# A change to a kernel

A Trainium2 kernel in raw Bass. Each change is traced through the code before it is run; then its result is given, and at the end why.

## The inputs

From the reference program:

~~~python
kernel_name = 'mk_seq_preln_d1_jaxref_r4_13ca23'
~~~

The reference program's inputs, by name, type and shape:

~~~text
L0_attn_x: float32 [8, 512, 256]
L0_attn_wq: float32 [256, 256]
L0_attn_wk: float32 [256, 256]
L0_attn_wv: float32 [256, 256]
L0_attn_wo: float32 [256, 256]
L0_attn_wg1: float32 [256, 128]
L0_attn_wg2: float32 [128, 256]
L0_attn_norm_w: float32 [256]
L0_ffn_centroids: float32 [8, 256]
L0_ffn_ln_g: float32 [8, 256]
L0_ffn_ln_b: float32 [8, 256]
L0_ffn_w1: float32 [8, 1024, 256]
L0_ffn_b1: float32 [8, 1024]
L0_ffn_w2: float32 [8, 256, 1024]
L0_ffn_b2: float32 [8, 256]
~~~

## The kernel

This version passes the check below. Parts that the changes do not touch are left out, as marked.

~~~python
from contextlib import ExitStack
from collections import namedtuple
import numpy as np
import concourse.bass as bass
from concourse import mybir
ALU = mybir.AluOpType
ACT = mybir.ActivationFunctionType
F32 = mybir.dt.float32
BF16 = mybir.dt.bfloat16
F32R = mybir.dt.float32r
I32 = mybir.dt.int32
U8 = mybir.dt.uint8
AX_X = mybir.AxisListType.X
P = 128
EPS = 1e-5
Step = namedtuple("Step", "half par of")
def before(s, n):
    v = s.par - n
    return Step(s.half + v // s.of, v % s.of, s.of)
def number(s):
    return s.half * s.of + s.par
def need(eng, sem, per, s, k):
    base = per * s.par + k + 1
    if not isinstance(s.half, int):
        eng.wait_ge(sem, s.half * (s.of * per) + base)
    elif s.of * per * s.half + base > 1:
        eng.wait_ge(sem, s.of * per * s.half + base)
def start_at_one(eng, sems):
    for s in sems:
        eng.sem_inc(s, 1)
def build_program(nc, x, wq, wk, wv, wo, wg1, wg2, norm_w, centroids_t, ln_g, ln_b, w1_t, b1, w2_t, b2, out):
    NSEQ, T, D = x.shape
# ... lines 33 to 35 left out
    TJ = T // P
    DC = D // P
    H = D // P
    NCH = H * TJ
    FC = F // P
    N = NSEQ * T
# ... lines 42 to 44 left out
    LEVELS = 7
    MASKED = 5
    HALF = P // 2
# ... lines 48 to 56 left out
    assert EARLY * T > E * (P - 1) + (NA - 1) * P
    assert D == 2 * P and T == 4 * P and G1 == P and NSEQ % 2 == 0 and E == 8
    rows = nc.dram_tensor("rows_by_expert", (E * REGION, RW), I32, kind="Internal").ap()
    ctx = ExitStack()
    with ctx:
        def sb(name, shape, dt):
            return ctx.enter_context(nc.sbuf_tensor(name, shape, dt))
        def sem(name):
            return ctx.enter_context(nc.semaphore(name))
        w2_sb = sb("w2_sb", [P, E * FC * D], F32)
        PHASE1_AB = 24576
        ARENA = 33808
        arena_at = -(-nc.sbuf_base // 32) * 32
        arena = sb("arena", [P, ARENA], F32)
        assert nc.sbuf_base == arena_at + 4 * ARENA
        class Layout:
            def __init__(self, at, end):
                self.at, self.end = at, end
            def take(self, n):
                self.at += n
                assert self.at <= self.end, (self.at, self.end)
                return arena[:, self.at - n:self.at]
            def take_rounded(self, name, n):
                self.take(n)
                return nc.alloc_sbuf_tensor_at(name, [P, n], F32R, offset=arena_at + 4 * (self.at - n))[:, :]
        lay = Layout(0, PHASE1_AB)
        x_sb = [lay.take(TJ * D) for _ in range(2)]
# ... lines 84 to 90 stand in the diff
            kq[i] = lay.take(2 * H * T)
            decay[i] = lay.take(2 * H * T)
            v_sb[i] = lay.take(TJ * D)
            gate[i] = lay.take(TJ * D)
            attn_t[i] = lay.take(NCH * P)
        take_of(0)
        wq_sb = lay.take(DC * D)
        wk_sb = lay.take(DC * D)
        wv_sb = lay.take(DC * D)
        wg1_sb = lay.take(DC * G1)
        wg2_sb = lay.take(D)
        dead_at = lay.at
        take_of(1)
        k_tok = lay.take((TJ - 1) * D)
        state = lay.take((TJ - 1) * D)
        lay = Layout(PHASE1_AB, ARENA)
        o_sb = lay.take(TJ * D)
# ... lines 108 to 114 stand in the diff
        mask_f = x1[:, 0:LEVELS * 2 * HALF]
        lay3 = Layout(0, dead_at)
        w1_now = [lay3.take(DC * F) for _ in range(SLOTS)]
        gathered = [lay3.take(RW + 2)[:, 0:RW] for _ in range(SLOTS)]
        h_sb = lay3.take(F)
        h_act = lay3.take(F)
        h_at = lay3.at - F
        lay3.at = dead_at - F
        h_low = lay3.take_rounded("h_low", F)
        h_high = nc.alloc_sbuf_tensor_at("h_high", [P, F], F32R, offset=arena_at + 4 * h_at)[:, :]
        lay4 = Layout(dead_at, PHASE1_AB)
        w2_high = [lay4.take_rounded(f"w2_high{i}", FC * D) for i in range(2)]
        w2_low = [lay4.take_rounded(f"w2_low{i}", FC * D) for i in range(2)]
# ... lines 128 to 141 left out
        ge_f = lay2.take(TS * E)
        by_ge = lay2.take(TS * E)
        per_tile = lay2.take(7 * TS)
        k_mix = [sb(f"k_mix{i}", [P, PAIRS * P], F32)[:, :] for i in range(2)]
        b2_sb = arena[:, h_at + F:h_at + F + E * D]
# ... lines 147 to 152 stand in the diff
        xl_t = [over_masks[:, i * DC * P:(i + 1) * DC * P] for i in range(2)]
        y_sb = over_masks[:, 2 * DC * P:2 * DC * P + D]
        norm_col = sb("norm_col", [P, DC], F32)
        cent_sb = sb("cent_sb", [P, DC * E], F32)
        g_col = sb("g_col", [P, E * DC], F32)
        b_col = sb("b_col", [P, E * DC], F32)
        b1_col = sb("b1_col", [P, E * FC], F32)
        aff = sb("aff", [P, TJ * E], F32)
        iota_e = sb("iota_e", [P, E], F32)
        iota_t = sb("iota_t", [P, TS], F32)
        iota_p = sb("iota_p", [P, 1], F32)
        minus_half = sb("minus_half", [P, 2 * TJ], F32)
        tile_expert = sb("tile_expert", [P, TS], I32)
        take_idx = sb("take_idx", [P, TS], I32)
        put_of = sb("put_of", [P, TS], I32)
        skip = sb("skip", [P, TS], F32)
        aff_best = sb("aff_best", [P, TJ], F32)
        stat = {n: sb(f"{n}_stat", [P, TJ, 6], F32) for n in "xou"}
        mom = {n: sb(f"{n}_mom", [P, TJ, 2], F32) for n in "xou"}
        var_eps = {n: sb(f"{n}_vareps", [P, (2 if n == "u" else 1) * TJ], F32) for n in "xou"}
        rstd = {n: sb(f"{n}_rstd", [P, (2 if n == "u" else 1) * TJ], F32) for n in "xou"}
        shift = {n: sb(f"{n}_shift", [P, (2 if n == "u" else 1) * TJ], F32) for n in "xou"}
        neg_mean = {n: sb(f"{n}_neg_mean", [P, TJ], F32) for n in "xou"}
        base_scale = sb("base_scale", [P, TJ], F32)
        bank_a = [ctx.enter_context(nc.psum_tensor(f"bank_a{i}", [P, 512], F32)) for i in range(2)]
# ... lines 178 to 190 left out
        s_const = sem("constants_ready")
# ... lines 192 to 194 left out
        s_stat = {n: sem(f"{n}_stats") for n in "xou"}
        s_mom = {n: sem(f"{n}_moments") for n in "xou"}
# ... lines 197 to 203 left out
        s_xn = sem("xn_ready")
        s_tp = sem("xn_transposed")
        s_xnt = sem("xnt_ready")
        s_kz = sem("kz_done")
        s_k = sem("k_ready")
        s_f = sem("f_ready")
        s_f0 = sem("decay0_ready")
        s_qz = sem("qz_done")
        s_qs = sem("q_sigmoid_ready")
        s_q = sem("q_ready")
        s_g1z = sem("g1z_done")
        s_g1 = sem("g1_ready")
        s_vz = sem("vz_done")
        s_v = sem("v_ready")
        s_gz = sem("gatez_done")
        s_gate = sem("gate_ready")
# ... lines 220 to 225 stand in the diff
        s_up = sem("level_update")
        s_mix = sem("keys_mixed")
        s_pick = sem("level_picked")
        s_wide = sem("wide_levels_picked")
        s_k7 = sem("k_transposed")
        s_kt = sem("k_tok_ready")
        s_kv = sem("kv_done")
        s_state = sem("state_ready")
        s_o = sem("o_done")
        s_og = sem("o_gated")
        s_on = sem("on_ready")
        s_ot = sem("on_transposed")
        s_ont = sem("ont_ready")
# ... lines 239 to 241 left out
        s_x1t = sem("x1t_ready")
        s_affz = sem("aff_done")
        s_best = sem("best_ready")
        s_aff = sem("aff_ready")
        s_alpha = sem("alpha_ready")
        s_base = sem("base_ready")
        s_zn = sem("zn_ready")
# ... lines 249 to 258 left out
        s_xl = sem("xl_ready")
        s_h = sem("h_done")
        s_hb = sem("h_biased")
        s_hr = sem("h_ready")
# ... lines 263 to 272 left out
        def tree(buf, l):
            n = H * T
            at = 0 if l == 0 else 2 * n - (2 * n >> l)
            return buf[:, at:at + (n >> l)]
        def factor(buf, h, l, second):
            n = P >> (l + 1)
            return strided(tree(buf, l), h * TJ * 2 * n + 1 - second, [2 * n, TJ], [2, n], [0, 2 ** l])
        def strided(base, at, *dims):
            return bass.AP(base.tensor, base.offset + at, [list(base.ap[0]), *[list(d) for d in dims]])
        K_EVEN, Q_EVEN, Q_ODD, K_ODD = 0, P, 2 * P, 3 * P
        PAIR = 4 * P
# ... lines 284 to 288 left out
        def chunk(buf, h, c, which):
            at = (h * TJ // 2 + c // 2) * PAIR + which[c % 2]
            return buf[:, at:at + P]
# ... lines 292 to 330 left out
        def pipeline(eng, step):
            def at(i):
# ... lines 333 to 335 left out
            for i in range(NSEQ + 1):
                at(i)
# ... lines 338 to 353 left out
        def _(sp):
# ... lines 355 to 364 left out
            for e in range(E):
                w = slice(e * FC * D, (e + 1) * FC * D)
                sp.dma_start(w2_sb[:, w], w2_t[:, w]).then_inc(s_w2, 16)
            def step(a, b, c, nxt):
                ahead = before(nxt, -1) if nxt is not None else None
                if ahead is not None and number(ahead) < NSEQ:
                    need_apart(sp, s_xn, TJ, a, TJ)
                    sp.dma_start(tiles(x_sb[ahead.par]), seq_rows(x_t, ahead)).then_inc(s_x[ahead.par], 16)
# ... lines 373 to 375 left out
                if a is None:
                    need(sp, s_o, 2, c, 2)
                    need(sp, s_og, 2, c, 2)
                    need(sp, s_state, 5, c, 5)
                    need(sp, s_dz, H, b, H)
                    need(sp, s_q0, 1, b, 1)
                    for n in range(SLOTS):
                        fetch_w1(tile(n))
            def fetch_w1(t):
                p = t.par
# ... lines 386 to 396 left out
        def _(pool):
            start_at_one(pool, [*s_ve.values(), *s_neg.values(), *s_rstd.values(), *s_shift.values(), s_sloti, s_tree, s_qk, s_q0, s_bscale])
# ... lines 399 to 408 left out
            own(pool.memset(ones[:, :], 1.0))
# ... lines 410 to 422 left out
            pool.sem_inc(s_const, 1)
            def make_masks():
                pool.memset(mask_f, 1.0).then_inc(s_setup, 1)
                for side in range(2):
                    pool.wait_ge(s_setup, made + 1 + side * 2 * LEVELS)
                    for l in range(LEVELS):
                        h = 2 ** l
                        for odd in range(2):
                            at = (2 * l + odd) * HALF
                            view = mask_f[:, at:at + HALF].rearrange("p (n h) -> p n h", h=h)
# ... lines 433 to 437 left out
                pool.wait_ge(s_setup, made + 1 + 4 * LEVELS)
                pool.sem_inc(s_mask, 1)
            def norm(n, s):
                need_apart(pool, s_mom[n], TJ, s, TJ)
                pool.tensor_scalar(neg_mean[n][:, :], mom[n][:, :, 0], -1.0, None, ALU.mult).then_inc(s_neg[n], 1)
# ... lines 443 to 447 left out
                pool.tensor_tensor(shift[n][:, :], neg_mean[n][:, :], rstd[n][:, :], ALU.mult).then_inc(s_shift[n], 1)
            def double_norm(s):
                need_apart(pool, s_mom["u"], TJ, s, TJ)
                pool.tensor_scalar(neg_mean["u"][:, :], mom["u"][:, :, 0], -1.0, None, ALU.mult).then_inc(s_neg["u"], 1)
                pool.tensor_scalar(var_eps["u"][:, 0:TJ], mom["u"][:, :, 1], EPS, None, ALU.add).then_inc(s_ve["u"], 1)
                pool.tensor_scalar(var_eps["u"][:, TJ:2 * TJ], mom["u"][:, :, 1], 1.0 + EPS, EPS * EPS, ALU.mult,
# ... lines 454 to 458 left out
                pool.tensor_tensor(shift["u"][:, :].rearrange("p (two j) -> p two j", two=2),
                                   neg_mean["u"][:, :].unsqueeze(1).broadcast_to([P, 2, TJ]),
                                   rstd["u"][:, :].rearrange("p (two j) -> p two j", two=2), ALU.mult).then_inc(s_shift["u"], 1)
                pool.tensor_scalar(base_scale[:, :], rstd["u"][:, 0:TJ], 1.0, None, ALU.add).then_inc(s_bscale, 1)
            def scatter_rows(c):
# ... lines 464 to 467 left out
                need_apart(pool, s_zn, TJ, c, TJ)
                need_apart(pool, s_base, TJ, c, TJ)
                need_apart(pool, s_alpha, 1, c, 1)
# ... lines 471 to 474 left out
            def step(a, b, c, nxt):
                if c is not None and b is not None:
                    need(pool, s_on, TJ, c, 0)
                    norm("o", c)
                if c is not None and number(c) > 0:
                    scatter_rows(before(c, 1))
                if a is None:
                    pool.wait_ge(s_idx, 2)
                    need(pool, s_o, 2, c, 2)
                    need(pool, s_state, 5, c, 5)
# ... lines 485 to 491 stand in the diff
                    for l in range(1, LEVELS + 1):
                        if l > 1:
# ... lines 494 to 499 stand in the diff
                    pool.tensor_tensor(split_chunks(qk), split_chunks(q_raw), keys(kq[a.par]), ALU.mult).then_inc(s_qk, 1)
                if c is not None:
                    need(pool, s_zn, TJ, c, 0)
                    need(pool, s_base, TJ, c, 0)
                    need(pool, s_aff, 1, c, 0)
                    double_norm(c)
                if a is None:
                    need(pool, s_on, TJ, b, 0)
                    norm("o", b)
                if nxt is not None:
                    need(pool, s_xn, TJ, nxt, 0)
# ... lines 511 to 518 stand in the diff
                pool.indirect_dma_start(out=gathered[p].bitcast(I32), out_offset=None, in_=rows,
                                        in_offset=bass.IndirectOffsetOnAxis(ap=take_idx[:, n:n + 1], axis=0)).then_inc(s_rows[p], 16)
            def target(n):
                p = n % SLOTS
                pool.wait_ge(s_rows[p], 16 * (n // SLOTS) + 16)
                pool.tensor_scalar(put_of[:, n:n + 1], gathered[p][:, 2 * D + 1:2 * D + 2], skip[:, n:n + 1], None, ALU.add).then_inc(s_put, 1)
# ... lines 525 to 545 left out
                turn(n)
            pool.wait_ge(s_row_out[1], 16 * TJ * (NSEQ - EARLY))
            pool.wait_ge(s_idx, 5)
            for n in range(NA - SLOTS, TILES):
                turn(n)
            for p in range(SLOTS):
# ... lines 552 to 558 stand in the diff
            def copy(dst, src):
                return act.activation(dst, src, ACT.Copy)
            def mix(b, l, h):
                need(act, s_lev, H * LEVELS, b, H * (l - 1) + h + 1 if l > 0 else 0)
                if l == 0:
                    need(act, s_k, H, b, h + 1)
                for odd in range(2):
                    if l > 0:
                        need(act, s_up, 2 * H * LEVELS, b, 2 * (H * (l - 1) + h) + odd + 1)
                    copy(mixed_to(k_mix[l % 2], h, l, odd), mixed_from(kq[b.par], h, l, odd)).then_inc(s_mix, 1)
            def wide_pick(b, l):
                h = 2 ** l
                need(act, s_lev, H * LEVELS, b, H * l + H)
                if l == MASKED:
                    need(act, s_at0, H, b, H)
                for odd in range(2):
                    for n in range(HALF // h):
                        p0 = (2 * n + odd) * h
                        scores = bank_l[l % 2][p0:p0 + h, :].rearrange("p (m two s) -> p m two s", m=PAIRS, two=2)[:, :, odd, n * h:(n + 1) * h]
                        copy(strided(attn_t[b.par][p0:p0 + h, :], (P if odd else h) + n * 2 * h, [2 * P, PAIRS], [1, h]), scores).then_inc(s_wide, 1)
# ... lines 579 to 581 left out
            def x_norm(a):
                need(act, s_shift["x"], 1, a, 1)
                need(act, s_tp, DC, a, 0)
                for j in range(TJ):
                    normed("x", tiles(xn)[:, j], x_sb[a.par], a, j, s_xn)
            def xn_copy(a, i):
# ... lines 588 to 590 left out
                copy(xn_t[:, i * T:(i + 1) * T], bank_a[i][:, :]).then_inc(s_xnt, 1)
            def k_sigmoid(a, h):
# ... lines 593 to 595 left out
                act.activation(keys(kq[a.par], h), split_chunks(bank_a[h][:, :]), ACT.Sigmoid).then_inc(s_k, 1)
            def one_minus_k(a, h):
                if h == 0:
                    need(act, s_up, 2 * H * LEVELS, before(a, 2), 2 * H * LEVELS)
                need(act, s_k, H, a, h + 1)
                act.activation(split_chunks(tree(decay[a.par], 0)[:, h * T:(h + 1) * T]), keys(kq[a.par], h), ACT.Copy,
                               bias=1.0, scale=-1.0).then_inc(s_f, 1)
            def q_sigmoid(a, h):
                need(act, s_qz, H, a, h + 1)
                if h == 0:
                    need(act, s_qk, 1, a, 0)
                    need(act, s_q0, 1, a, 0)
                act.activation(q_raw[:, h * T:(h + 1) * T], bank_a[h][:, :], ACT.Sigmoid).then_inc(s_qs, 1)
            def o_norm(c, j):
                need(act, s_shift["o"], 1, c, 1)
                normed("o", tiles(o_sb)[:, j], o_sb, c, j, s_on)
            def o_copy(c, i):
# ... lines 613 to 618 stand in the diff
                copy(g1_t, bank_a[0][:, :]).then_inc(s_g1, 1)
            def k_tok_copies(b):
                need(act, s_k7, 1, b, 1)
                need(act, s_kv, 2, b, 0)
                copy(k_tok[:, 0:512], bank_b[0][:, :]).then_inc(s_kt, 1)
                copy(k_tok[:, 512:768], bank_b[1][:, 0:256]).then_inc(s_kt, 1)
            def x1_copies(c):
                need(act, s_affz, 1, c, 0)
                for i in range(DC):
                    need(act, s_t2, DC, c, i + 1)
                    copy(x1_t[:, i * T:(i + 1) * T], bank_c[i][:, :]).then_inc(s_x1t, 1)
            def v_copy(a, i):
                if i == 0:
                    need(act, s_o, 2, before(a, 2), 2)
                need(act, s_vz, 2, a, i + 1)
                copy(v_sb[a.par][:, i * 512:(i + 1) * 512], bank_a[1 - i][:, :]).then_inc(s_v, 1)
            def gate_sigmoid(a, i):
                if i == 0:
# ... lines 637 to 642 stand in the diff
                n = number(c)
                copy(tiles(row_sb, RW)[:, :, 2 * D + 1], ids[:, n * TJ:(n + 1) * TJ]).then_inc(s_alpha, 1)
            def rows_of(c):
                need(act, s_shift["u"], 1, c, 1)
                need(act, s_bscale, 1, c, 1)
                n = number(c)
                if n > 0:
                    act.wait_ge(s_row_out[n > EARLY], 16 * TJ * (n - EARLY if n > EARLY else n))
                for j in range(TJ):
                    act.activation(tiles(row_sb, RW)[:, j, 0:D], tiles(x1)[:, j], ACT.Identity,
                                   bias=shift["u"][:, TJ + j:TJ + j + 1],
                                   scale=rstd["u"][:, TJ + j:TJ + j + 1]).then_inc(s_zn, 1)
                    act.activation(tiles(row_sb, RW)[:, j, D:2 * D], tiles(x1)[:, j], ACT.Identity,
                                   bias=shift["u"][:, j:j + 1], scale=base_scale[:, j:j + 1]).then_inc(s_base, 1)
            def step(a, b, c, nxt):
                def of(s, f, *args):
                    if s is not None:
                        f(s, *args)
# ... lines 661 to 684 left out
                    for h in range(H):
                        of(b, mix, l, h)
                of(b, wide_pick, 5)
                of(a, q_sigmoid, 1)
                of(b, wide_pick, 6)
# ... lines 690 to 702 stand in the diff
                if isinstance(t.half, int):
                    act.wait_ge(s_idx, 1 if number(t) < NA else 3)
                e = act.value_load(expert_of(t), min_val=0, max_val=E - 1)
                need(act, s_zt, 1, t, 1)
                need(act, s_h, 2, before(t, 2), 2)
                for i in range(DC):
                    act.activation(xl_t[t.par % 2][:, i * P:(i + 1) * P], bank_b[0][:, i * P:(i + 1) * P], ACT.Identity,
                                   bias=b_col[:, bass.ds(e * DC + i, 1)], scale=g_col[:, bass.ds(e * DC + i, 1)]).then_inc(s_xl, 1)
            def relu(t):
                need(act, s_ye, 1, t, 0)
                for i in range(2):
                    need(act, s_hb, 2, t, i + 1)
                    w = slice(i * F // 2, (i + 1) * F // 2)
                    act.activation((h_high if in_parts(t) else h_act)[:, w], h_sb[:, w], ACT.Relu).then_inc(s_hr, 1)
            def high_part(t):
                e = act.value_load(expert_of(t), min_val=0, max_val=E - 1)
                if isinstance(t.half, int) and number(t) in (NA, NA + 1):
                    need(act, s_o, 2, LAST_SEQ, 2)
                    need(act, s_og, 2, LAST_SEQ, 2)
                need(act, s_ye, 1, before(t, 2), 1)
                copy(w2_high[t.par % 2], w2_of(e)).then_inc(s_whi, 1)
            def turn(t):
                relu(t)
                if exists(before(t, -1)) and in_parts(before(t, -1)):
                    high_part(before(t, -1))
# ... lines 728 to 733 stand in the diff
            need(act, s_pick, 2 * MASKED, LAST_SEQ, 2 * MASKED)
            gains(tile(0))
            gains(tile(1))
            for j in range(TJ):
                o_norm(LAST_SEQ, j)
# ... lines 739 to 753 left out
        def _(pe):
            start_at_one(pe, [s_tp, s_kz, s_qz, s_g1z, s_vz, s_gz, s_dz, s_lev, s_k7, s_kv, s_o, s_ot, s_y, s_t2, s_affz, s_rank, s_zt, s_h, s_ye])
            def level(b, l, h):
                buf = kq[b.par]
                if l == 0:
                    need(pe, s_q0, 1, b, 1)
                need(pe, s_mix, 2 * H * LEVELS, b, 2 * (H * l + h + 1))
                if l <= MASKED + 1:
                    need(pe, s_pick, 2 * MASKED, b, 2 * max(l - 1, 0))
# ... lines 763 to 766 left out
            def transposes(a, i):
                need(pe, s_xn, TJ, a, TJ)
                need(pe, s_at0, H, a, 0)
                for j in range(TJ):
                    m = pe.transpose(bank_a[i][:, j * P:(j + 1) * P], tiles(xn)[:, j, i * P:(i + 1) * P], ident[:, :])
                m.then_inc(s_tp, 1)
            def channels(w, width, h, bank, i):
                return pe.matmul(bank[:, :], w[:, i * width + h * P:i * width + (h + 1) * P], xn_t[:, i * T:(i + 1) * T],
                                 start=(i == 0), stop=(i == DC - 1))
            def k_proj(a, h, i):
                need(pe, s_xnt, DC, a, max(h, i) + 1)
                m = channels(wk_sb, D, h, bank_a[h], i)
                if i == DC - 1:
                    m.then_inc(s_kz, 1)
            def q_proj(a, h, i):
                need(pe, s_k, H, a, h + 1)
                m = channels(wq_sb, D, h, bank_a[h], i)
                if i == DC - 1:
                    m.then_inc(s_qz, 1)
            def g1_proj(a, i):
                need(pe, s_q, H, a, 1)
                m = channels(wg1_sb, G1, 0, bank_a[0], i)
                if i == DC - 1:
                    m.then_inc(s_g1z, 1)
            def v_proj(a, half):
                if half == 0:
                    need(pe, s_q, H, a, 2)
                else:
                    need(pe, s_g1, 1, a, 1)
                for j in range(2):
                    for i in range(DC):
                        t0 = i * T + (2 * half + j) * P
                        m = pe.matmul(bank_a[1 - half][:, j * D:(j + 1) * D], xn_t[:, t0:t0 + P], wv_sb[:, i * D:(i + 1) * D],
                                      start=(i == 0), stop=(i == DC - 1))
                m.then_inc(s_vz, 1)
            def gate_proj(a, half):
                need(pe, s_g1, 1, a, 1)
                need(pe, s_v, 2, a, half + 1)
                for j in range(2):
                    t0 = (2 * half + j) * P
# ... lines 807 to 815 stand in the diff
                for c in range(TJ - 1):
                    for h in range(H):
                        n = c * H + h
                        m = pe.transpose(bank_b[n // 4][:, n % 4 * P:(n % 4 + 1) * P],
                                         chunk(kq[b.par], h, c, KEY), ident[:, :])
                m.then_inc(s_k7, 1)
            def key_values(b):
                need(pe, s_v, 2, b, 2)
                for c in range(TJ - 1):
                    for h in range(H):
                        n = c * H + h
                        if n % 4 == 0:
                            need(pe, s_kt, 2, b, n // 4 + 1)
                        if n == 4:
                            m.then_inc(s_kv, 1)
                        m = pe.matmul(bank_b[n // 4][:, n % 4 * P:(n % 4 + 1) * P], k_tok[:, n * P:(n + 1) * P],
                                      v_sb[b.par][:, n * P:(n + 1) * P], start=True, stop=True)
                m.then_inc(s_kv, 1)
            def outputs(b, half, between=None):
                need(pe, s_pick, 2 * MASKED, b, 2 * MASKED)
                need(pe, s_wide, 6, b, 6)
                need(pe, s_state, 5, b, 5)
                for c in (2 * half, 2 * half + 1):
                    for h in range(H):
                        dst = bank_b[half][:, c % 2 * D + h * P:c % 2 * D + (h + 1) * P]
                        t0 = h * T + c * P
                        if c > 0:
                            n = (c - 1) * H + h
                            pe.matmul(dst, chunk(kq[b.par], h, c, QUERY), state[:, n * P:(n + 1) * P], start=True, stop=False)
                        m = pe.matmul(dst, attn_t[b.par][:, t0:t0 + P], v_sb[b.par][:, c * D + h * P:c * D + (h + 1) * P],
# ... lines 846 to 851 left out
            def o_transposes(c, i):
                if i == 0:
                    need(pe, s_aff, 1, c, 0)
                else:
                    need(pe, s_x1t, DC, c, 0)
                    need(pe, s_slot, 2, c, 0)
                for j in range(TJ):
                    need(pe, s_on, TJ, c, TJ if i else j + 1)
                    m = pe.transpose(bank_c[i][:, j * P:(j + 1) * P], tiles(o_sb)[:, j, i * P:(i + 1) * P], ident[:, :])
                m.then_inc(s_ot, 1)
            def out_proj(c, half, j):
                need(pe, s_ont, DC, c, DC)
                for i in range(DC):
                    t0 = i * T + (2 * half + j) * P
                    m = pe.matmul(bank_c[half][:, j * D:(j + 1) * D], o_t[:, t0:t0 + P], wo_sb[:, i * D:(i + 1) * D],
# ... lines 867 to 875 left out
            def affinity(c, n):
                j, i = n // DC, n % DC
                if n == 0:
                    need(pe, s_x1t, DC, c, DC)
                m = pe.matmul(bank_c[0][:, j * E:(j + 1) * E], x1_t[:, i * T + j * P:i * T + (j + 1) * P],
                              cent_sb[:, i * E:(i + 1) * E], start=(i == 0), stop=(i == DC - 1))
                if n == DC * TJ - 1:
                    m.then_inc(s_affz, 1)
            def ranks(c):
                need(pe, s_route, 6, c, 6)
                need(pe, s_x1t, DC, c, DC)
                if number(c) in (EARLY - 1, NSEQ - 1):
                    pe.matmul(bank_c[1][:, E * TJ:E * (TJ + 1)], ones[:, :], upto5[:, :, TJ], start=True, stop=True).then_inc(s_total, 1)
                pe.matmul(bank_c[1][:, 0:E * TJ], earlier, hot5[:, :, 1:TJ + 1], start=True, stop=False)
                pe.matmul(bank_c[1][:, 0:E * TJ], ones[:, :], upto5[:, :, 0:TJ], start=False, stop=True).then_inc(s_rank, 1)
            def step(a, b, c, nxt):
                def of(s, f, *args):
                    if s is not None:
                        f(s, *args)
                if b is not None and isinstance(b.half, int) and number(b) == 0:
                    pe.wait_ge(s_wo, DC)
                    pe.wait_ge(s_small, 64)
                    for i in range(DC):
                        m = pe.matmul(bank_c[0][:, 0:E], ones[:, :], cent_sb[:, i * E:(i + 1) * E], start=(i == 0), stop=(i == DC - 1))
# ... lines 900 to 955 left out
            def z_transposes(t):
                p = t.par
                pe.wait_ge(s_rows[p], t.half * 16 + 16)
                need(pe, s_xl, DC, t, 0)
# ... lines 960 to 962 left out
            def up(t):
                need(pe, s_xl, DC, t, DC)
                pe.wait_ge(s_w1[t.par], t.half * 16 + 16)
                for k in range(FC):
                    if k % 4 == 0:
                        need(pe, s_hb, 2, before(t, 1), k // 4 + 1)
                    for i in range(DC):
                        m = pe.matmul(bank_a[k // 4][:, k % 4 * P:(k % 4 + 1) * P], w1_now[t.par][:, i * F + k * P:i * F + (k + 1) * P],
                                      xl_t[t.par % 2][:, i * P:(i + 1) * P], start=(i == 0), stop=(i == DC - 1))
                    if k % 4 == 3:
                        m.then_inc(s_h, 1)
            def down(t):
                p = t.par % 2
# ... lines 976 to 979 left out
                for k in range(FC):
                    if k % 4 == 0:
                        need(pe, s_hr, 2, t, k // 4 + 1)
# ... lines 983 to 985 left out
            def down_in_parts(t):
                p = t.par % 2
# ... lines 988 to 990 left out
                for k in range(FC):
                    if k % 4 == 0:
                        need(pe, s_hr, 2, t, k // 4 + 1)
                    h, w = slice(k * P, (k + 1) * P), slice(k * D, (k + 1) * D)
# ... lines 995 to 1002 left out
            def turn(t):
                if exists(before(t, -1)):
                    up(before(t, -1))
                if exists(before(t, -2)):
                    z_transposes(before(t, -2))
                if in_parts(t):
                    down_in_parts(t)
# ... lines 1010 to 1015 stand in the diff
            need(pe, s_og, 2, c, 2)
            z_transposes(tile(0))
            z_transposes(tile(1))
            ranks(LAST_BUT_ONE)
            need(pe, s_at0, H, c, H)
# ... lines 1021 to 1024 left out
            need(pe, s_pick, 2 * MASKED, c, 2 * MASKED)
            need(pe, s_wide, 6, c, 6)
# ... lines 1027 to 1033 left out
            for n in range(DC * TJ):
                affinity(c, n)
            turn(tile(3))
            ranks(c)
            for n in range(4, NA):
                turn(tile(n))
# ... lines 1040 to 1046 stand in the diff
                    dve.bn_stats(stat[n][:, j, :], tiles(src)[:, j]).then_inc(s_stat[n], 1)
            def moments(n, s):
                need(dve, s_shift[n], 1, s, 0)
                for j in range(TJ):
                    need_apart(dve, s_stat[n], TJ, s, j + 1)
                    dve.bn_aggr(mom[n][:, j, :], stat[n][:, j, :]).then_inc(s_mom[n], 1)
# ... lines 1053 to 1055 left out
            def x_stats(a):
                dve.wait_ge(s_x[a.par], a.half * 16 + 16)
                need(dve, s_mom["x"], TJ, a, 0)
                stats("x", x_sb[a.par], a)
            def update(b, l, h):
                need(dve, s_lev, H * LEVELS, b, H * l + h + 1)
                if l > 0:
                    need(dve, s_tree, LEVELS, b, l)
                    need(dve, s_up, 2 * H * LEVELS, b, 2 * (H * (l - 1) + h + 1))
                for second in range(2):
                    half = updated(kq[b.par], h, l, second)
                    dve.tensor_tensor(half, half, factor(decay[b.par], h, l, second), ALU.mult).then_inc(s_up, 1)
            def pick(b, l):
                if l == 0:
                    need_apart(dve, s_at0, H, b, H)
                else:
                    need_apart(dve, s_pick, 2 * MASKED, b, 2 * l)
                for odd in range(2):
                    m0 = (2 * l + odd) * PAIRS * HALF
# ... lines 1075 to 1080 stand in the diff
                dve.tensor_tensor(attn_t[a.par][:, h * T:(h + 1) * T].rearrange("p (n t) -> p n t", t=P),
                                  bank_a[1 - h][:, :].rearrange("p (n t) -> p n t", t=P),
                                  ident[:, :].unsqueeze(1).broadcast_to([P, TJ, P]), ALU.mult).then_inc(s_at0, 1)
            def affinities(c):
                need(dve, s_rstd["u"], 1, c, 1)
                need(dve, s_affz, 1, c, 1)
                dve.tensor_tensor(by_e(aff[:, :]), by_e(bank_c[0][:, 0:TJ * E]),
                                  rstd["u"][:, 0:TJ].unsqueeze(2).broadcast_to([P, TJ, E]), ALU.mult).then_inc(s_aff, 1)
                need(dve, s_aff, 1, c, 1)
                need(dve, s_alpha, 1, c, 0)
                dve.tensor_reduce(aff_best[:, :], by_e(aff[:, :]), AX_X, ALU.max).then_inc(s_best, 1)
            def route(c):
# ... lines 1093 to 1099 left out
                dve.scalar_tensor_tensor(out=by_e(is_max), in0=by_e(is_max), scalar=-float(E), in1=over_j(iota_e[:, :]),
                                         op0=ALU.mult, op1=ALU.add).then_inc(s_route, 1)
# ... lines 1102 to 1110 left out
                dve.tensor_tensor_scan(out=upto, data0=carry, data1=hot, initial=0.0, op0=ALU.mult, op1=ALU.add).then_inc(s_route, 1)
# ... lines 1112 to 1124 left out
            def tile_counts(region, more):
                own(dve.tensor_tensor(n_e, end_e, region, ALU.subtract))
# ... lines 1127 to 1129 left out
                own(dve.tensor_tensor_scan(out=t_upto, data0=ones[:, 0:E], data1=nt_e, initial=0.0, op0=ALU.mult, op1=ALU.add))
# ... lines 1131 to 1137 left out
            def tile_rows(region, n):
                number_1, sum_at, row = column_of(0, n), column_of(2, n), column_of(4, n)
                own(dve.tensor_tensor(at_e, nt_e, t_upto, ALU.subtract))
                own(dve.scalar_tensor_tensor(out=at_e, in0=at_e, scalar=float(P), in1=region, op0=ALU.mult, op1=ALU.add))
                own(dve.tensor_tensor(d_at[:, 0:E - 1], at_e[:, 1:E], at_e[:, 0:E - 1], ALU.subtract))
                own(dve.tensor_scalar(row_at[:, 0:1], at_e[:, 0:1], -float(P), None, ALU.add))
                own(dve.tensor_tensor(row_at[:, 1:2], row_at[:, 0:1], iota_p[:, 0:1], ALU.add))
                own(dve.tensor_tensor(table(by_ge, n), table(ge_f, n), over_tiles(d_at[:, 0:E - 1], n), ALU.mult))
                own(dve.tensor_reduce(sum_at, table(by_ge, n), AX_X, ALU.add))
                own(dve.scalar_tensor_tensor(out=row, in0=number_1, scalar=float(P), in1=sum_at, op0=ALU.mult, op1=ALU.add))
            def early_tables():
# ... lines 1149 to 1153 left out
                own(dve.tensor_tensor(rest_e[:, 1:E], t_upto[:, 1:E], t_upto[:, 0:E - 1], ALU.subtract))
                own(dve.tensor_copy(rest_e[:, 0:1], t_upto[:, 0:1]))
                own(dve.scalar_tensor_tensor(out=rest_e, in0=rest_e, scalar=float(P), in1=region_e, op0=ALU.mult, op1=ALU.add))
            def last_tables(part):
# ... lines 1158 to 1165 left out
                else:
                    own(dve.tensor_tensor(d_last[:, 0:E - 1], end_e[:, 1:E], end_e[:, 0:E - 1], ALU.subtract))
                    own(dve.tensor_scalar(last_e[:, 0:1], end_e[:, 0:1], -1.0, None, ALU.add))
                    own(dve.tensor_tensor(table(by_ge, n), table(ge_f, n), over_tiles(d_last[:, 0:E - 1], n), ALU.mult))
# ... lines 1170 to 1172 left out
                    own(dve.scalar_tensor_tensor(out=beyond, in0=iota_t[:, 0:n], scalar=1.0, in1=number_1, op0=ALU.add, op1=ALU.subtract))
                    own(dve.scalar_tensor_tensor(out=row, in0=beyond, scalar=float(P), in1=row, op0=ALU.mult, op1=ALU.add))
                    own(dve.tensor_tensor(row, row, last_row, ALU.is_gt))
                    dve.tensor_scalar(skip[:, NA:TS], row, float(SKIP), None, ALU.mult).then_inc(s_idx, 1)
            def slots(c):
# ... lines 1178 to 1182 left out
                dve.tensor_tensor(by_e(place), bank_c[1][:, 0:E * TJ].rearrange("p (e j) -> p j e", e=E),
                                  hot5[:, :, 1:TJ + 1].rearrange("p e j -> p j e"), ALU.mult).then_inc(s_slot, 1)
                need(dve, s_slot, 2, c, 1)
                dve.tensor_reduce(slot_f[:, n * TJ:(n + 1) * TJ], by_e(place), AX_X, ALU.add).then_inc(s_slot, 1)
            def centre():
                dve.wait_ge(s_csum, 1)
                cent = cent_sb[:, :].rearrange("p (c e) -> p c e", e=E)
                dve.scalar_tensor_tensor(out=cent, in0=bank_c[0][:, 0:E].unsqueeze(1).broadcast_to([P, DC, E]), scalar=-1.0 / D,
                                         in1=cent, op0=ALU.mult, op1=ALU.add).then_inc(s_cent, 1)
            def decays(a, h):
                need(dve, s_f, H, a, h + 1)
                f = tree(decay[a.par], 0)[:, h * T:(h + 1) * T]
                dve.scalar_tensor_tensor(out=f, in0=f, scalar=0.5, in1=f, op0=ALU.is_equal,
                                         op1=ALU.subtract).then_inc(s_f0, 1)
            def q_mult(a, h):
                need(dve, s_qs, H, a, h + 1)
                dve.tensor_tensor(q_raw[:, h * T:(h + 1) * T], bank_a[h][:, :], q_raw[:, h * T:(h + 1) * T],
                                  ALU.mult).then_inc(s_q, 1)
            def residual(c, half):
                need(dve, s_y, 2, c, half + 1)
                if half == 0:
                    dve.wait_ge(s_xres, number(c) * 16 + 16)
                    need(dve, s_zn, TJ, c, 0)
                    need(dve, s_base, TJ, c, 0)
                    need(dve, s_t2, DC, c, 0)
                w = slice(half * 512, half * 512 + 512)
                dve.tensor_tensor(x1[:, w], bank_c[half][:, :], x_res[:, w], ALU.add).then_inc(s_x1, 1)
            def states(b):
                need(dve, s_kv, 2, b, 1)
                f7 = tree(decay[b.par], LEVELS)
                dve.tensor_copy(state[:, 0:D], bank_b[0][:, 0:D]).then_inc(s_state, 1)
                for c in range(1, TJ - 1):
                    for h in range(H):
                        n = c * H + h
                        if h == 0:
                            need(dve, s_state, 5, b, 2 * c - 1)
                        if n == 4:
                            need(dve, s_kv, 2, b, 2)
                        dve.scalar_tensor_tensor(out=state[:, n * P:(n + 1) * P], in0=state[:, (n - H) * P:(n - H + 1) * P],
                                                 scalar=f7[:, h * TJ + c:h * TJ + c + 1],
                                                 in1=bank_b[n // 4][:, n % 4 * P:(n % 4 + 1) * P],
                                                 op0=ALU.mult, op1=ALU.add).then_inc(s_state, 1)
            def gating(b, i):
                if i == 0:
                    need(dve, s_gate, 2, b, 2)
                    need(dve, s_ot, DC, b, 0)
                need(dve, s_o, 2, b, i + 1)
                w = slice(i * 512, i * 512 + 512)
                dve.scalar_tensor_tensor(out=o_sb[:, w], in0=bank_b[i][:, :], scalar=QSCALE, in1=gate[b.par][:, w],
                                         op0=ALU.mult, op1=ALU.mult).then_inc(s_og, 1)
            def step(a, b, c, nxt):
                def of(s, f, *args):
                    if s is not None:
                        f(s, *args)
                def output(b, affinities_of=None, diagonal_of=None):
                    of(diagonal_of, attn_diagonal, 0)
                    of(b, gating, 0)
                    if b is not None:
                        need(dve, s_og, 2, b, 1)
# ... lines 1242 to 1251 left out
                if c is not None and b is not None:
                    need(dve, s_og, 2, c, 2)
# ... lines 1254 to 1278 left out
                if a is None:
                    states(b)
                    output(b, c)
                    route(c)
                    need(dve, s_og, 2, b, 2)
                    sums("o", o_sb, (2, 3))
                    moments("o", b)
# ... lines 1286 to 1291 stand in the diff
                    centre()
                output(b, c, a)
                of(c, route)
                if b is None:
                    dve.wait_ge(s_mask, 1)
                    dve.tensor_copy(masks[:, :].rearrange("p (l m s) -> p l m s", m=PAIRS, s=HALF),
                                    mask_f.rearrange("p (l s) -> p l s", s=HALF).unsqueeze(2).broadcast_to([P, 2 * LEVELS, PAIRS, HALF])).then_inc(s_mask, 1)
# ... lines 1299 to 1301 left out
            for i in range(DC):
                dve.tensor_scalar(wo_sb[:, i * D:(i + 1) * D], wo_sb[:, i * D:(i + 1) * D], norm_col[:, i:i + 1], None,
                                  ALU.mult).then_inc(s_wo, 1)
            pipeline(dve, step)
            def bias_h(t, n):
# ... lines 1307 to 1309 left out
                need(dve, s_hr, 2, t, 0)
# ... lines 1311 to 1314 left out
                dve.tensor_tensor(h_sb[:, n * 512:(n + 1) * 512].rearrange("p (k t) -> p k t", t=P),
                                  bank_a[n][:, :].rearrange("p (k t) -> p k t", t=P),
                                  b.unsqueeze(2).broadcast_to([P, FC // 2, P]), ALU.add).then_inc(s_hb, 1)
            def finish(t):
                p = t.par
# ... lines 1320 to 1326 left out
                dve.scalar_tensor_tensor(out=y_out[p], in0=y_sb, scalar=gathered[p][:, 2 * D:2 * D + 1],
                                         in1=gathered[p][:, D:2 * D], op0=ALU.mult, op1=ALU.add).then_inc(s_yo, 1)
            def w2_low_part(t):
                e = dve.value_load(expert_of(t), min_val=0, max_val=E - 1)
                need(dve, s_whi, 1, t, 1)
                dve.tensor_tensor(w2_low[t.par % 2], w2_of(e), w2_high[t.par % 2], ALU.subtract).then_inc(s_wlo, 1)
            def h_low_part(t, n):
                need(dve, s_ye, 1, t, 0)
                need(dve, s_hb, 2, t, n + 1)
                need(dve, s_hr, 2, t, n + 1)
                w = slice(n * 512, (n + 1) * 512)
                dve.scalar_tensor_tensor(out=h_low[:, w], in0=h_sb[:, w], scalar=0.0, in1=h_high[:, w],
                                         op0=ALU.max, op1=ALU.subtract).then_inc(s_hlo, 1)
# ... lines 1340 to 1384 left out
def kernel(**inputs):
# ... lines 1386 to 1394 left out
    E, F, D = g["ffn_w1"].shape
# ... lines 1396 to 1413 left out
~~~

## The check

Each version is built for the chip and then run in the instruction-level simulator with its race detector on. The run must end, and the outputs must be finite and agree with the reference within bounds. A version can fail by a data race, a semaphore race, a deadlock, NaN or inf, wrong values, a read of memory that it has not written, or a refusal by the build. The simulator fills memory that was never written with NaN and refuses most reads of bytes that still belong to an earlier tile. The race detector takes semaphore waits and drains, with what follows from them, as order. Queue order serves between TensorE's matmuls and transposes, except in the row-tile case below; on another engine it does not order a compute instruction's write after an earlier compute instruction's read, whatever the distance. It also counts as data races, when nothing orders them, two engines on one PSUM bank and 32-partition quadrant, reads included; two matmuls from different row tiles of one tiling mode into one bank and quadrant; and two Pool instructions in which different Q7 cores both read or both write the same 16 partitions, the cores being counted from each operand's start partition. A wait on an engine's compute instruction covers its earlier compute instructions. Most reads of SBUF or PSUM bytes last written under another tensor's name are refused, padding included.

## Change 1, to the kernel above

~~~diff
--- before.py
+++ after.py
@@ -84,7 +84,8 @@
         xn = lay.take(TJ * D)
         xn_t = lay.take(DC * T)
         q_raw = lay.take(H * T)
-        qk = lay.take(H * T)
+        qk_low = lay.take_rounded("qk_low", H * T)
+        qk = arena[:, lay.at - H * T:lay.at]
         g1_t = lay.take(T)
         kq, decay, v_sb, gate, attn_t = ([None, None] for _ in range(5))
         def take_of(i):
@@ -108,7 +109,8 @@
         o_t = lay.take(DC * T)
         x_res = lay.take(TJ * D)
         x1 = lay.take(TJ * D)
-        x1_t = lay.take(DC * T)
+        x1_t = o_t
+        qk_high = lay.take_rounded("qk_high", H * T)
         wo_sb = lay.take(DC * D)
         lay2 = Layout(lay.at, ARENA - TJ * RW)
         row_sb = Layout(ARENA - TJ * RW, ARENA).take(TJ * RW)
@@ -147,6 +149,7 @@
         assert h_at + F + E * D <= dead_at - F
         ident = sb("ident", [P, P], F32)
         ones = sb("ones", [P, P], F32)
+        ones_r = sb("ones_rounded", [P, P], F32R)
         masks = sb("masks", [P, LEVELS * NCH * HALF], U8)
         y_out = [k_mix[i // 2][:, i % 2 * D:(i % 2 + 1) * D] for i in range(SLOTS)]
         over_masks = masks[:, :].bitcast(F32)
@@ -220,6 +223,9 @@
         s_qk = sem("qk_ready")
         s_tree = sem("decay_tree")
         s_q0 = sem("q0_ready")
+        s_qkhi = sem("qk_high_ready")
+        s_qklo = sem("qk_low_ready")
+        s_ones = sem("ones_rounded")
         s_dz = sem("diag_summed")
         s_at0 = sem("attn_diag_set")
         s_lev = sem("level_scores")
@@ -485,7 +491,7 @@
                     pool.wait_ge(s_row_out[0], 16 * TJ * EARLY)
                     for n in range(SLOTS):
                         gather(n)
-                if a is not None:
+                def decay_tree():
                     dec = decay[a.par]
                     need(pool, s_f0, H, a, H)
                     need(pool, s_state, 5, before(a, 2), 5)
@@ -494,6 +500,9 @@
                             need(pool, s_tree, LEVELS, a, l - 1)
                         two = tree(dec, l - 1).rearrange("p (n two) -> p n two", two=2)
                         pool.tensor_tensor(tree(dec, l), two[:, :, 0], two[:, :, 1], ALU.mult).then_inc(s_tree, 1)
+                if a is not None:
+                    if b is not None:
+                        decay_tree()
                     need(pool, s_q, H, a, H)
                     need(pool, s_k, H, a, H)
                     need(pool, s_dz, H, a, 0)
@@ -511,8 +520,11 @@
                     norm("x", nxt)
                 if a is not None:
                     need(pool, s_o, 2, before(a, 2), 2)
+                    need(pool, s_f0, H, a, H)
                     pool.tensor_tensor(queries(kq[a.par]), q_raw.rearrange("p (m s) -> p m s", s=2 * P),
-                                       tree(dec, 0).rearrange("p (m s) -> p m s", s=2 * P), ALU.mult).then_inc(s_q0, 1)
+                                       tree(decay[a.par], 0).rearrange("p (m s) -> p m s", s=2 * P), ALU.mult).then_inc(s_q0, 1)
+                    if b is None:
+                        decay_tree()
             def gather(n):
                 p = n % SLOTS
                 need(pool, s_yo, 1, Step(n // SLOTS - 1, p, SLOTS), 1)
@@ -552,7 +564,7 @@
                 pool.wait_ge(s_out[p], 16 * ((TILES - p + SLOTS - 1) // SLOTS))
         @block.scalar
         def _(act):
-            start_at_one(act, [s_wide, s_mix, s_xn, s_f, s_on, s_xnt, s_k, s_qs, s_g1, s_v, s_gate, s_kt, s_ont, s_x1t, s_alpha, s_zn, s_base, s_xl, s_hr])
+            start_at_one(act, [s_wide, s_qkhi, s_mix, s_xn, s_f, s_on, s_xnt, s_k, s_qs, s_g1, s_v, s_gate, s_kt, s_ont, s_x1t, s_alpha, s_zn, s_base, s_xl, s_hr])
             act.dma_start(wg1_sb.rearrange("p (c n) -> p c n", c=DC), wg1.rearrange("(c p) n -> p c n", p=P)).then_inc(s_wvg, 16)
             act.dma_start(wv_sb.rearrange("p (c n) -> p c n", c=DC), wv.rearrange("(c p) n -> p c n", p=P)).then_inc(s_wvg, 16)
             act.dma_start(wg2_sb, wg2).then_inc(s_wvg, 16)
@@ -613,6 +625,7 @@
                 need(act, s_ot, DC, c, i + 1)
                 if i == 0:
                     need(act, s_y, 2, c, 0)
+                    need(act, s_affz, 1, c, 0)
                 copy(o_t[:, i * T:(i + 1) * T], bank_c[i][:, :]).then_inc(s_ont, 1)
             def g1_copy(a):
                 need(act, s_g1z, 1, a, 1)
@@ -637,6 +650,10 @@
                     need(act, s_og, 2, before(a, 2), 2)
                 need(act, s_gz, 2, a, i + 1)
                 act.activation(gate[a.par][:, i * 512:(i + 1) * 512], bank_a[1 - i][:, :], ACT.Sigmoid).then_inc(s_gate, 1)
+            def qk_high_part(a, h):
+                need(act, s_qk, 1, a, 1)
+                need(act, s_dz, H, a, 0)
+                copy(qk_high[:, h * T:(h + 1) * T], qk[:, h * T:(h + 1) * T]).then_inc(s_qkhi, 1)
             def alphas(c):
                 need(act, s_best, 1, c, 1)
                 act.activation(tiles(row_sb, RW)[:, :, 2 * D], aff_best[:, :], ACT.Sigmoid)
@@ -690,13 +707,21 @@
                 of(b, k_tok_copies)
                 of(a, g1_copy)
                 of(a, v_copy, 0)
+                if b is not None:
+                    of(a, qk_high_part, 0)
                 of(a, v_copy, 1)
+                if b is None:
+                    of(a, qk_high_part, 0)
+                of(a, qk_high_part, 1)
                 of(a, gate_sigmoid, 0)
                 of(c, x1_copies)
                 of(a, gate_sigmoid, 1)
-                of(nxt, x_norm)
+                if b is not None:
+                    of(nxt, x_norm)
                 of(a, mix, 0, 0)
                 of(a, mix, 0, 1)
+                if b is None:
+                    of(nxt, x_norm)
                 of(c, rows_of)
                 of(c, alphas)
             def gains(t):
@@ -728,6 +753,8 @@
                 if exists(before(t, -2)):
                     gains(before(t, -2))
             x_norm(Step(0, 0, 2))
+            act.wait_ge(s_const, 1)
+            copy(ones_r[:, :], ones[:, :]).then_inc(s_ones, 1)
             pipeline(act, step)
             act.wait_ge(s_small, 64)
             act.sem_inc(s_whi, 1 + NA)
@@ -807,9 +834,11 @@
                     m = pe.matmul(bank_a[1 - half][:, j * D:(j + 1) * D], g1_t[:, t0:t0 + P], wg2_sb[:, :], start=True, stop=True)
                 m.then_inc(s_gz, 1)
             def diagonal(a, h):
-                need(pe, s_qk, 1, a, 1)
+                need(pe, s_qkhi, H, a, h + 1)
+                need(pe, s_qklo, H, a, h + 1)
                 need(pe, s_gate, 2, a, h + 1)
-                pe.matmul(bank_a[1 - h][:, :], ones[:, :], qk[:, h * T:(h + 1) * T], start=True, stop=True).then_inc(s_dz, 1)
+                pe.matmul(bank_a[1 - h][:, :], ones_r[:, :], qk_high[:, h * T:(h + 1) * T], start=True, stop=False)
+                pe.matmul(bank_a[1 - h][:, :], ones_r[:, :], qk_low[:, h * T:(h + 1) * T], start=False, stop=True).then_inc(s_dz, 1)
             def k_transposes(b):
                 need(pe, s_up, 2 * H * LEVELS, b, 2 * H * LEVELS)
                 need(pe, s_og, 2, b, 0)
@@ -1010,6 +1039,7 @@
                 else:
                     down(t)
             pe.wait_ge(s_const, 1)
+            pe.wait_ge(s_ones, 1)
             pe.wait_ge(s_wqk, 32)
             pipeline(pe, step)
             c = LAST_SEQ
@@ -1040,7 +1070,7 @@
             rounds(pe, turn)
         @block.vector
         def _(dve):
-            start_at_one(dve, [*s_stat.values(), *s_mom.values(), s_f0, s_q, s_up, s_pick, s_state, s_og,
+            start_at_one(dve, [*s_stat.values(), *s_mom.values(), s_qklo, s_f0, s_q, s_up, s_pick, s_state, s_og,
                                s_x1, s_at0, s_aff, s_best, s_route, s_slot, s_hb, s_yb, s_yo])
             def sums(n, src, js):
                 for j in js:
@@ -1075,6 +1105,10 @@
                     mask = masks[:, m0:m0 + PAIRS * HALF].rearrange("p (m n h) -> p m n h", m=PAIRS, h=2 ** l)
                     scores = bank_l[l % 2][:, :].rearrange("p (m two s) -> p m two s", m=PAIRS, two=2)[:, :, odd, :]
                     dve.copy_predicated(picked(attn_t[b.par], l, odd), mask, scores.rearrange("p m (n h) -> p m n h", h=2 ** l)).then_inc(s_pick, 1)
+            def qk_low_part(a, h):
+                need(dve, s_qkhi, H, a, h + 1)
+                w = slice(h * T, (h + 1) * T)
+                dve.tensor_tensor(qk_low[:, w], qk[:, w], qk_high[:, w], ALU.subtract).then_inc(s_qklo, 1)
             def attn_diagonal(a, h):
                 need(dve, s_o, 2, before(a, 2), 2)
                 need(dve, s_dz, H, a, h + 1)
@@ -1286,6 +1320,8 @@
                     return
                 of(b, states)
                 of(nxt, x_stats)
+                for h in range(H):
+                    of(a, qk_low_part, h)
                 if nxt is None:
                     early_tables()
                 if b is not None and c is None:
~~~

### Trace

1. Hunks in order.
- Layout: `qk` becomes an arena view over the bytes of a new F32R tensor `qk_low`.
- `x1_t` becomes `o_t`; the freed 1024 words hold `qk_high` (F32R).
- `ones_r` is added, 512 bytes per partition.
- Semaphores `s_qkhi`, `s_qklo`, `s_ones` are added.
- Pool: the decay products move into `decay_tree()`. It runs before the `qk` product if `b` exists, and after the `s_q0` product if `b is None`. The `s_q0` product gains a wait on `s_f0`.
- ACT: `qk_high_part` is added, `o_copy` gains a wait on `s_affz`, `x_norm(nxt)` moves after `mix` in the first step, and `ones_r` is written.
- PE: `diagonal` becomes two accumulating F32R matmuls, with a wait on `s_ones`.
- DVE: `qk_low_part` is added, after `states` and `x_stats`.

2. Layout. D=256 and T=512 give H=DC=2 and TJ=4. `x1_t` took DC*T=1024 words and `qk_high` takes H*T=1024, so `wo_sb` and `lay2` do not move. The low part replaces 1024 with 1024. Only `ones_r` grows the total, by 512 bytes. The full sum cannot be formed, since TS and several allocation lines are left out.

3. Can PE read `qk_low` under the wrong name? Pool writes `qk` as arena, and ACT and DVE read it as arena. `tensor_tensor(qk_low[:, w], qk[:, w], qk_high[:, w], ...)` then writes the same bytes as `qk_low`, and PE reads `qk_low`. For h=0 only words 0..511 change name, so ACT's h=1 read of 512..1023 still meets arena bytes. DVE waits on `s_qkhi` h+1, so ACT has already read that half. The next `qk` product waits `need(pool, s_dz, H, a, 0)`, after both previous diagonals. Names and order hold.

4. `qk_high`: ACT writes after `need(act, s_dz, H, a, 0)`, that is after the previous PE reads, and DVE's reads precede `s_qklo`, which the diagonal awaits. In the final phase `w1_now` overlays `qk`, and `fetch_w1` follows `need(sp, s_dz, H, b, H)`. Closed.

5. Diagonal operands: both sides are F32R, written as F32R by ACT or DVE, with N=512, one bank. The first matmul has `start=True`, the second `start=False, stop=True` on the same bank and columns, with nothing between, so the second adds as the Trainium skill's PSUM page describes for `first_mm`. The high and low parts sum to nearly fp32. `ones_r` is written before `s_ones`, which PE awaits before its pipeline. No fault here.

6. `x1_t = o_t`: may `x1_copies` overwrite `o_t` under `out_proj`? It waits `s_t2`, an increment on transposes of `x1`. Those follow `residual`, which waits `s_y` from `out_proj`. In the other direction, `o_copy` of the next sequence now waits `need(act, s_affz, 1, c, 0)`, so the previous affinity reads are over. It cannot add a cycle: `o_transposes` at i=0 already awaits `s_aff` of the previous sequence, which follows its `s_affz`. Closed.

7. First step on ACT: `x_norm(nxt)` now follows `mix(a,0,*)`. `mix` at l=0 waits `s_lev` at 0 and `s_k`, neither of which needs `xn` of sequence 1. Pool's `norm("x", nxt)` waits `s_mom`, from DVE's statistics, not from ACT's `x_norm`. No cycle appears.

8. Pool's reordering. Who reads what the tree writes? `for l in range(1, LEVELS + 1)` makes seven levels, each with one `s_tree` increment. The semaphore begins at 1, so for sequence 0 level l is complete at value l+1, and level 7 at 8.

DVE `update(b, l, h)` reads `tree(buf, l)` for l=0..6 and waits `need(dve, s_tree, LEVELS, b, l)`: value 2 at l=1, 4 at l=3, 7 at l=6. The largest wait is 7, so these cover levels 1 to 6 only.

9. Level 7 is read in `states`: `f7 = tree(decay[b.par], LEVELS)`, then `scalar=f7[:, h * TJ + c:...]` from c=1. Its printed waits are `s_kv` and `s_state`; none is on `s_tree`. What ordered it before? Pool issued the whole tree before the `s_q0` product, and `level` at l=0 has `need(pe, s_q0, 1, b, 1)`. Since a wait on an engine's compute instruction covers its earlier compute instructions, the chain was tree 7, `s_q0`, PE level 0, `s_lev`, DVE. With `b` present that chain still stands.

10. For sequence 0, `b is None`, and Pool issues `qk`, `norm("x", nxt)`, the `s_q0` product and only then `decay_tree()`. `s_q0` at 2 says nothing about the tree. Does `s_kv` reach it? `key_values` follows `s_kt`, then `k_transposes`, which waits `s_up` for all 28 updates. The last updates wait `s_tree` at 7, so level 6 is done. Level 7 is a separate Pool instruction issued after it, with its increment taking `s_tree` to 8, and no printed wait asks for that value for sequence 0 in `states`.

11. Could a later Pool signal reach DVE before `states(0)` in step 1? Pool there has c=None, so no `norm("o")` and no scatter; it runs the tree of sequence 1, then `s_qk`(1), `norm("x")` for sequence 2, `s_q0`(1).
- `s_qk`(1) is awaited by `qk_high_part`, issued on ACT after `k_tok_copies(b)` and `v_copy(a, 0)`; it leads to `qk_low_part`, which DVE issues after `states`.
- `q_sigmoid` of sequence 1 waits `s_qk` and `s_q0` at k=0, that is sequence 0's, both before the late tree.
- `of(nxt, x_stats)` also comes after `states`.
- `diagonal(a, 0)` needs `s_qklo`, again after `states`.
- `s_mask` comes from `make_masks`, which the printed `step` on Pool does not call.
Lines 1254 to 1278 of DVE's step are left out; a wait there is not shown, and the printed reader has none.

12. The remaining place in this hunk: the `s_q0` product reads level 0 of the decay and now has `need(pool, s_f0, H, a, H)`, so its input is ordered. The tree's overwrite for later sequences waits `s_state` of sequence a-2. Both close; only the read of level 7 for sequence 0 is open.

13. Weighing: names, PSUM accumulation, the `o_t` alias and progress all hold on the printed lines. The first fault expected is DVE's `states` reading the level 7 decay of sequence 0 with nothing ordering it after Pool's write. In time the write is likely far earlier, so values would be right, but the race detector goes by order. The forecast is a data race in SBUF, with some doubt for the lines left out.

Verdict before the run: it fails with a data race (chance of passing: 14 in 100).

### Result

The version failed with a data race.

~~~text
RaceCondition: Single-core race (core 0)
READ(arena) without proper synchronization with prior op WRITE(arena) which is Pool instruction #67, but this READ is only synchronized with Pool instructions through #66.
Prior Instruction I-644 :  PL TensorTensor wait:S[decay_tree]>=7 out=[dt.float32@arena_set+10736:[[33808, 128], [1, 8]]] in=[dt.float32@arena_set+10720:[[33808, 128], [2, 8]], dt.float32@arena_set+10721:[[33808, 128], [2, 8]]] op=AluOpType.mult  update:S[decay_tree]++1
Current Instruction I-7674 : DVE TensorScalarPtr wait:S[state_ready]>=2 out=[dt.float32@arena_set+24064:[[33808, 128], [1, 128]]] in=[dt.float32@arena_set+23808:[[33808, 128], [1, 128]], dt.float32@arena_set+10737:[[33808, 128], [1, 1]], dt.float32@bank_b0_set+256:[[512, 128], [1, 128]]] op0=AluOpType.mult reverse0=False op1=AluOpType.add reverse1=False apply_transpose=False is_tensor_scalar_addr=False is_scalar_tensor_tensor=True is_tensor_tensor_scan=False negate_second_output=False  update:S[state_ready]++1
~~~

## Trying a fix

Step 10 found this fault. Prior I-644, Pool #67, waits `decay_tree`>=7 and writes level 7 at 10736; current I-7674 is `states` on DVE reading 10737 (h=0, c=1), ordered only through #66, level 6. The reader must wait for sequence 0's `s_tree` value of 8.

~~~diff
--- before.py
+++ after.py
@@ -1244,4 +1244,5 @@
             def states(b):
                 need(dve, s_kv, 2, b, 1)
+                need(dve, s_tree, LEVELS, b, LEVELS)
                 f7 = tree(decay[b.par], LEVELS)
                 dve.tensor_copy(state[:, 0:D], bank_b[0][:, 0:D]).then_inc(s_state, 1)
~~~

For sequence 0 the new wait is for 0 + 7 + 1 = 8, which only level 7 supplies, so every read of `f7` follows its write. The late tree waits on nothing from `states(0)`, so no cycle appears. Sequence 1's first increment comes later on the same Pool queue, like other counted streams here. No space is added. The remaining doubt is a second fault in the rounded tensors or in left-out lines. Chance of passing: 84 in 100.

The patched version passed the check.

The run confirms that a wait for `s_tree` at 8 on sequence 0 closes the read, and that it brings no deadlock and uncovers no second fault in the simulator; the patched version was not run on a chip. It cures the fault and keeps the whole change. The copy into `state[:, 0:D]`, which does not use `f7`, now waits too.

## Why change 1 failed

Of an engine's own compute instructions, an order that readers get through another compute instruction's increment on that engine covers only the instruction that carries that increment and those issued before it. Before the change, `s_q0` followed the whole tree, and `level` at l=0 passed that order on through `s_lev`, so `states` needed no wait of its own.

The rule comes from the checker and the Trainium skill's architecture page: engines run independently and only semaphores order them. The missing order is therefore real on a chip too. A stale read would need Pool to lag through the transposes, copies and matmuls that precede `states`; this was not tried on a chip.

The trace in hindsight. Steps 9 and 10 decided it, and both hold. Recounted, the 28 updates, the waits 2, 4 and 7, and the final 8 all stand.

Step 11 rested partly on left-out lines of DVE's `step`; the message settles that no wait there covers the read for sequence 0. Step 2 left the space total open; the run got as far as a race report, so space was sufficient. The patched version, which adds only the wait in `states`, settles the closings on names, accumulation, the `o_t` alias and progress for the simulator only.

To carry over. When a producer block is moved past an increment that consumers used as its proof of completion, list every reader of every output, the last level included, and check that each is ordered after that output's write, by a wait of its own or a chain of waits that reaches the write's own increment or that of a later compute instruction of the same engine, or by a drain and what follows from it, in the first trip's special branch as well.
